# Widening the feed-forward tables and the transposed token rows from 65 to 128 partitions with zero padding

A Trainium2 kernel in raw Bass, reviewed for correctness before it was run.

## The reference

~~~python
import numpy as np
import jax
import jax.numpy as jnp
def _softmax(x, axis=-1):
    return jax.nn.softmax(x, axis=axis)
def _gelu(x):
    return jax.nn.gelu(x, approximate=True)
def _silu(x):
    return jax.nn.silu(x)
def _sigmoid(x):
    return jax.nn.sigmoid(x)
def _layernorm(x, axis=-1, eps=1e-05):
    m = jnp.mean(x, axis=axis, keepdims=True)
    v = jnp.var(x, axis=axis, keepdims=True)
    return (x - m) / jnp.sqrt(v + eps)
def _scatter_add(tgt, idx, src, axis=0):
    return tgt.at[idx].add(src)
def _segment_sum(src, seg, n):
    return jax.ops.segment_sum(src, seg, n)
kernel_name = 'mk_audio_tower_d1_tok_audfeat256_r4_3b5fea'
def setup_inputs(seed: int=0):
    np.random.seed(seed)
    _w = jnp.asarray
    def _rec_inputs():
        import jax
        import jax.numpy as jnp
        _rk = jax.random.key(seed)
        x = -0.000392918 + 0.999932 * jax.random.normal(jax.random.fold_in(_rk, 1), (4, 750, 128), jnp.float32)
        return x
    x = _rec_inputs()
    def _L0_tok_setup():
        import jax, jax.numpy as jnp
        from jax import lax
        import numpy as np
        BN_EPS = 0.001
        @jax.custom_vjp
        def ste_sign(x):
            return jnp.where(x >= 0, 1.0, -1.0).astype(x.dtype)
        def _ste_fwd(x):
            return (ste_sign(x), x)
        def _ste_bwd(x, g):
            return (g * (jnp.abs(x) <= 1.0).astype(g.dtype),)
        ste_sign.defvjp(_ste_fwd, _ste_bwd)
        key = jax.random.key(seed)
        ks = jax.random.split(key, 6)
        x = jax.random.normal(ks[0], (64, 512, 128), dtype=jnp.float32)
        kernel = jax.random.normal(ks[1], (3, 128, 64), dtype=jnp.float32) * 0.05
        bias = jax.random.normal(ks[2], (64,), dtype=jnp.float32) * 0.01
        beta = jax.random.normal(ks[3], (64,), dtype=jnp.float32) * 0.01
        moving_mean = jax.random.normal(ks[4], (64,), dtype=jnp.float32) * 0.1
        moving_var = jax.random.uniform(ks[5], (64,), dtype=jnp.float32) + 0.5
        return {'x': x, 'kernel': kernel, 'bias': bias, 'beta': beta, 'moving_mean': moving_mean, 'moving_var': moving_var}
    _L0_tok_all = _L0_tok_setup()
    _L0_tok_in = {k: v for k, v in _L0_tok_all.items() if k in ('kernel', 'bias', 'beta', 'moving_mean', 'moving_var')}
    del _L0_tok_all
    def _L0_attn_setup():
        import jax, jax.numpy as jnp
        import numpy as np
        B, N, D, H = (4, 256, 64, 8)
        key = jax.random.key(seed)
        k1, k2, k3 = jax.random.split(key, 3)
        x = jax.random.normal(k1, (B, N, D), dtype=jnp.float32)
        Wqkv = jax.random.normal(k2, (D, 3 * D * H), dtype=jnp.float32) * 0.02
        bqkv = jnp.zeros((3 * D * H,), dtype=jnp.float32)
        W0 = jax.random.normal(k3, (D * H, D), dtype=jnp.float32) * 0.02
        b0 = jnp.zeros((D,), dtype=jnp.float32)
        return {'x': x, 'Wqkv': Wqkv, 'bqkv': bqkv, 'W0': W0, 'b0': b0}
    _L0_attn_all = _L0_attn_setup()
    _L0_attn_in = {k: v for k, v in _L0_attn_all.items() if k in ('Wqkv', 'bqkv', 'W0', 'b0')}
    del _L0_attn_all
    def _L0_ffn_setup():
        import jax, jax.numpy as jnp
        import numpy as np
        INPUT_WIDTH = 64
        DEPTH = 7
        OUTPUT_WIDTH = 64
        N_NODES = 2 ** (DEPTH + 1) - 1
        key = jax.random.key(seed)
        k_x, k_w1, k_w2 = jax.random.split(key, 3)
        init1 = 1.0 / np.sqrt(INPUT_WIDTH)
        x = jax.random.normal(k_x, (2, 256, INPUT_WIDTH), dtype=jnp.float32)
        w1s = jax.random.uniform(k_w1, (N_NODES, INPUT_WIDTH), jnp.float32, -init1, init1)
        b1s = jnp.zeros((N_NODES,), jnp.float32)
        w2s = jax.random.uniform(k_w2, (N_NODES, INPUT_WIDTH, OUTPUT_WIDTH), jnp.float32, -init1, init1)
        b2s = jnp.zeros((N_NODES, OUTPUT_WIDTH), jnp.float32)
        return {'x': x, 'w1s': w1s, 'b1s': b1s, 'w2s': w2s, 'b2s': b2s}
    _L0_ffn_all = _L0_ffn_setup()
    _L0_ffn_in = {k: v for k, v in _L0_ffn_all.items() if k in ('w1s', 'b1s', 'w2s', 'b2s')}
    del _L0_ffn_all
    return {'x': x, 'L0_tok_kernel': _L0_tok_in['kernel'], 'L0_tok_bias': _L0_tok_in['bias'], 'L0_tok_beta': _L0_tok_in['beta'], 'L0_tok_moving_mean': _L0_tok_in['moving_mean'], 'L0_tok_moving_var': _L0_tok_in['moving_var'], 'L0_attn_Wqkv': _L0_attn_in['Wqkv'], 'L0_attn_bqkv': _L0_attn_in['bqkv'], 'L0_attn_W0': _L0_attn_in['W0'], 'L0_attn_b0': _L0_attn_in['b0'], 'L0_ffn_w1s': _L0_ffn_in['w1s'], 'L0_ffn_b1s': _L0_ffn_in['b1s'], 'L0_ffn_w2s': _L0_ffn_in['w2s'], 'L0_ffn_b2s': _L0_ffn_in['b2s']}
def reference(x, L0_tok_kernel, L0_tok_bias, L0_tok_beta, L0_tok_moving_mean, L0_tok_moving_var, L0_attn_Wqkv, L0_attn_bqkv, L0_attn_W0, L0_attn_b0, L0_ffn_w1s, L0_ffn_b1s, L0_ffn_w2s, L0_ffn_b2s):
    import jax
    import jax.numpy as jnp
    def _L0_tok_ref(x, kernel, bias, beta, moving_mean, moving_var):
        import jax, jax.numpy as jnp
        from jax import lax
        import numpy as np
        BN_EPS = 0.001
        @jax.custom_vjp
        def ste_sign(x):
            return jnp.where(x >= 0, 1.0, -1.0).astype(x.dtype)
        def _ste_fwd(x):
            return (ste_sign(x), x)
        def _ste_bwd(x, g):
            return (g * (jnp.abs(x) <= 1.0).astype(g.dtype),)
        ste_sign.defvjp(_ste_fwd, _ste_bwd)
        xq = ste_sign(x)
        kq = ste_sign(kernel)
        y = lax.conv_general_dilated(xq, kq, window_strides=(1,), padding='VALID', dimension_numbers=('NWC', 'WIO', 'NWC'))
        y = y + bias
        inv = lax.rsqrt(moving_var + BN_EPS)
        return (y - moving_mean) * inv + beta
    def _L0_attn_ref(x, Wqkv, bqkv, W0, b0):
        import jax, jax.numpy as jnp
        import numpy as np
        B, N, D, H = (4, 256, 64, 8)
        b, n, d = x.shape
        h = Wqkv.shape[1] // (3 * d)
        qkv = x @ Wqkv + bqkv
        q, k, v = jnp.reshape(qkv, (3, b, n, d, h))
        score = jnp.einsum('bnqh,btqh->bnth', q, k) * d ** (-0.5)
        attn = jax.nn.softmax(score, axis=1)
        av = jnp.einsum('bnnh,bnqh->bnqh', attn, v)
        out = av.reshape(b, n, d * h) @ W0 + b0
        return out
    def _L0_ffn_ref(x, w1s, b1s, w2s, b2s):
        import jax, jax.numpy as jnp
        import numpy as np
        INPUT_WIDTH = 64
        DEPTH = 7
        OUTPUT_WIDTH = 64
        N_NODES = 2 ** (DEPTH + 1) - 1
        B, S, D = x.shape
        flat_x = x.reshape(B * S, D)
        T = flat_x.shape[0]
        current = jnp.zeros((T,), dtype=jnp.int32)
        all_nodes = []
        all_logits = []
        for _ in range(DEPTH + 1):
            all_nodes.append(current)
            score = jnp.einsum('td,td->t', flat_x, w1s[current]) + b1s[current]
            all_logits.append(score)
            choice = ((jnp.sign(score) + 1.0) / 2.0).astype(jnp.int32)
            current = current * 2 + choice + 1
        logits = jnp.stack(all_logits, axis=1)
        path_weights = jax.nn.gelu(jnp.abs(logits), approximate=False)
        out = jnp.zeros((T, OUTPUT_WIDTH), dtype=x.dtype)
        for i in range(DEPTH + 1):
            nodes_i = all_nodes[i]
            t_i = jnp.einsum('td,tdo->to', flat_x, w2s[nodes_i]) + b2s[nodes_i]
            out = out + t_i * path_weights[:, i][:, None]
        return out.reshape(B, S, OUTPUT_WIDTH)
    h = _L0_tok_ref(x, L0_tok_kernel, L0_tok_bias, L0_tok_beta, L0_tok_moving_mean, L0_tok_moving_var)
    h = h + _L0_attn_ref(_layernorm(h, axis=-1), L0_attn_Wqkv, L0_attn_bqkv, L0_attn_W0, L0_attn_b0)
    h = h + _L0_ffn_ref(_layernorm(h, axis=-1), L0_ffn_w1s, L0_ffn_b1s, L0_ffn_w2s, L0_ffn_b2s)
    return h
_drawn_inputs = setup_inputs
def setup_inputs(seed=0):
    import zlib
    import numpy as np
    out = dict(_drawn_inputs(seed))
    spreads = {'L0_attn_bqkv': (0.0, 2.0),
     'L0_attn_b0': (0.0, 0.8),
     'L0_ffn_b1s': (0.0, 0.367),
     'L0_ffn_b2s': (0.0, 0.8)}
    factors = {'L0_tok_bias': 57.177,
     'L0_tok_beta': 50.571,
     'L0_tok_moving_mean': 8.0,
     'L0_attn_Wqkv': 64.0,
     'L0_attn_W0': 64.0}
    for name, (base, spread) in spreads.items():
        noise = np.random.default_rng([zlib.crc32(name.encode()), seed]).standard_normal(out[name].shape)
        drawn = base * np.exp(spread * noise) if base else spread * noise
        out[name] = jnp.asarray(drawn.astype(out[name].dtype))
    for name, factor in factors.items():
        out[name] = (out[name] * factor).astype(out[name].dtype)
    return out
~~~

## The kernel before

This version passed the check below.

Parts that the change does not touch are left out, as marked.

~~~python
from contextlib import ExitStack
import numpy as np
import concourse.bass as bass
from concourse import mybir
B, NIN, CIN = 4, 750, 128
TAPS, D = 3, 64
N = NIN - TAPS + 1
H = 8
NPAIR = H // 2
DEPTH = 8
NODES = 2 ** DEPTH - 1
LEAVES = 2 ** (DEPTH - 1)
P = 128
NT = -(-N // P)
START = [min(t * P, N - P) for t in range(NT)]
DUP = NT * P - N
TT = B * NT
XP = 125
XB = NIN // XP
T = B * N
NP3 = 250
QN = 3 * NP3
PAD = QN + 2
XW = T + 2
G = 32
OVG = 96
STAT = LEAVES * G
SLOTS = STAT + OVG * G
ST_TILES, OV_TILES = STAT // P, OVG * G // P
F_TILES = ST_TILES + OV_TILES
C_ONE, C_W, C_H, C_ID = D, D + 1, D + 1 + DEPTH, 2 * D + 1 + DEPTH
RW = C_ID + 1
BIG = 1 << 20
LN_EPS, BN_EPS = 1e-5, 1e-3
T01, T23, T45, T6 = 0, 4, 20, 84
LOWN = T6 + 64
def tower(nc, x, k_tok, bias, beta, mean, var, Wqkv, bqkv, W0, b0, w1s, b1s, w2s, b2s, rows, out):
    f32, f16, bf16, i32, u32 = (mybir.dt.float32, mybir.dt.float16, mybir.dt.bfloat16,
                                mybir.dt.int32, mybir.dt.uint32)
    ALU = mybir.AluOpType
    ACT = mybir.ActivationFunctionType
    X = mybir.AxisListType.X
    ctx = ExitStack()
    with ctx:
        def sb(name, shape, dt=f32):
            return ctx.enter_context(nc.sbuf_tensor(name, shape, dt))
        def sem(name):
            return ctx.enter_context(nc.semaphore(name))
        w7 = sb("w7", [D + 1, LEAVES * D])
        pool_a = sb("pool_a", [P, 13 * PAD])
        st = pool_a[:, 0:6 * 3 * PAD // 2].bitcast(f16).rearrange("p (r a h n) -> p r a h n", r=3, a=3, h=2)
        qst, kst = st[:, :, 0], st[:, :, 1:3]
        hl0 = 6 * 3 * PAD // 2
        hl = pool_a[:, hl0:hl0 + 4 * PAD].bitcast(f16).rearrange("p (r k s n) -> p r k s n", r=2, k=2, s=2)
        wlow = pool_a[0:D + 1, 0:(LOWN + 2) * D]
        xhT = sb("xhT", [P, XW], f16)
        wq = sb("wq", [P, 2, 3 * H * D], f16)
        q32 = sb("q32", [P, 2, PAD])
        k32 = sb("k32", [P, 2, PAD])
        qk = sb("qk", [P, NT * P])
        vT = sb("vT", [P, 8, PAD])
        avT = sb("avT", [P, NPAIR, NT * P])
        xrow = sb("xrow", [P, TT, RW])
        xT2 = sb("xT2", [D + 1, NT * P])
        lm = sb("lm", [P, 2, NT, 256])
        L, M = lm[:, 0], lm[:, 1]
        ML = sb("ML", [P, NT, 256])
        gt = sb("gt", [P, NT, LEAVES])
        m7 = sb("m7", [P, TT, LEAVES], bf16)
        run = sb("run", [P, NT + 1, LEAVES], bf16)
        xin = lm[0:XP].rearrange("p a t n -> p (a t n)")[:, 0:B * XB * CIN].rearrange(
            "p (j c) -> p j c", c=CIN)
        sgn = avT[0:XP].rearrange("p j n -> p (j n)")[:, 0:B * XB * CIN // 2].bitcast(bf16).rearrange(
            "p (j c) -> p j c", c=CIN)
        wst = vT[:].rearrange("p j n -> p (j n)")[:, 0:3 * H * D]
# ... lines 76 to 112 left out
        ogi = sb("ogi", [P, 2], i32)
        og = sb("og", [P, 1], bf16)
        endg = sb("endg", [P, 1])
        ovb = sb("ovb", [P, LEAVES], bf16)
        giota = sb("giota", [P, OVG])
        ind = sb("ind", [P, OVG], bf16)
        lami = sb("lami", [1, OVG], i32)
        act_f = sb("act_f", [1, OVG + 1])
        nact = sb("nact", [1, 1], i32)
        NX = 4
        xs = vT[:].rearrange("p j n -> p (j n)")[:, 0:NX * 4 * RW].rearrange("p (r t c) -> p r t c", r=NX, t=4)
        z0 = NX * 4 * RW
        wy = vT[:].rearrange("p j n -> p (j n)")[:, z0:z0 + 2 * DEPTH * D].rearrange("p (r c) -> p r c", r=2)
        yv = vT[:].rearrange("p j n -> p (j n)")[:, z0 + 2 * DEPTH * D:z0 + 4 * DEPTH * D].rearrange(
            "p (r c) -> p r c", r=2)
        xsT = avT[0:D + 1].rearrange("p j n -> p (j n)")[:, 0:3 * 512].rearrange("p (r c) -> p r c", r=3)
        NO = 8
        yo = lm[:].rearrange("p a t n -> p (a t n)")[:, 0:NO * D].rearrange("p (r c) -> p r c", r=NO)
        S = [ctx.enter_context(nc.psum_tensor(f"S{i}", [P, 1024], f32)) for i in range(3)]
        U = ctx.enter_context(nc.psum_tensor("U", [P, 1024], f32))
        U_D = 1000
        NY = 6
        def y_bank(n):
            return ([S[1], S[2], U][n // 2 % 3])[:, 512 * (n % 2):512 * (n % 2) + 512]
        def banks(k):
            return k + 3 * max(0, k - ST_TILES)
        (s_par, s_w, s_bq, s_w0, s_w1, s_b1, s_tab, s_low, s_fill, s_id, s_seg) = [
            sem(n) for n in ("params_in", "wqkv_in", "bq_in", "w0_in", "w1_in",
                             "b1_in", "table_in", "low_table_in", "rows_filled", "consts_ready", "scatter_done")]
        (s_sgn, s_xtp, s_xtc, s_cv, s_h, s_sum, s_rs, s_xn, s_hi, s_xhl, s_xhp, s_xhT, s_wq, s_bn, s_kq, s_w1p,
         s_w1c, s_hb) = [sem(n) for n in (
            "signs", "x_blocks_T", "x_blocks_copied", "conv_done", "h_ready", "ln_sums", "ln_rstd", "ln_x",
            "x_hi", "x_lo", "xhat_T", "xhat_copied", "wq_split", "bn_ready", "kq_ready", "w1_T", "w1_copied",
            "h_plus_b0")]
        (s_uf, s_ue, s_score, s_max, s_exp, s_qc, s_kc, s_lo, s_prod, s_av) = [sem(n) for n in (
            "unit_filled", "unit_emptied", "scores", "maxima", "exps", "qk_hi_q", "qk_hi_k", "qk_lo", "qk_prod",
            "av_ready")]
        s_xin = [sem(f"x_in{b}") for b in range(B)]
        s_xsr = [sem(f"rows_in{r}") for r in range(NX)]
        s_outr = [sem(f"out_written{r}") for r in range(NO)]
        s_st = [sem(f"stacks_in{r}") for r in range(3)]
        (s_ex1, s_ex2, s_at, s_h2, s_c2, s_ss2, s_xh2, s_ml, s_lg, s_m7, s_rk, s_gelu) = [sem(n) for n in (
            "diag_shifted", "diag_exp", "at_ready", "h2_ready", "ln2_squares", "ln2_sumsq", "xhat2_ready",
            "masked_logits", "path_logits", "leaf_masks", "ranks", "gelu_done")]
        (s_cnt, s_og, s_pre, s_ind, s_lam, s_goff, s_slot, s_abs, s_ovb) = [sem(n) for n in (
            "leaf_counts", "leaf_groups", "group_prefix", "group_index", "group_leaf", "group_offsets", "slots",
            "abs_logits", "ovb")]
        (s_xp, s_xc, s_y, s_yv, s_wy, s_yo) = [sem(n) for n in (
            "xs_T", "xsT_copied", "y_ready", "y_moved", "weighted", "rows_out")]
        vs, ps_, as_ = sem("vector_step"), sem("pool_step"), sem("scalar_step")
        def chain(engine, s):
            n = [0]
            def link(ins):
                n[0] += 1
                ins.then_inc(s, 1)
                engine.wait_ge(s, n[0])
            return link
        def extras(u):
            b, ph = u // NPAIR - 1, u % NPAIR
            if b < 0:
                return []
            return [[("bc", b, 0), ("bc", b, 1), ("bc", b, 2)], [("bc", b, 3), ("o", b, 0)],
                    [("t", b, 0), ("l", b, 0), ("l", b, 1)], [None, None, ("r", b, 0)]][ph]
        NU = B * NPAIR
        AHEAD = 2
        units = [(k, w, 0) for w in range(AHEAD) for k in "qkv"]
        for u in range(NU + NPAIR):
            if u < NU and u + AHEAD < NU:
                units += [(k, u + AHEAD, 0) for k in "qkv"]
            if u + AHEAD == NU:
                units.append(("d", NU - 1, 0))
            units += [e for e in extras(u) if e]
# ... lines 185 to 187 left out
        def routing(b, eng, ops, link):
            eng.wait_ge(s_ue, unit_no[("l", b, 1)] + 1)
            if b >= 1:
                eng.wait_ge(s_lg, b)
# ... lines 192 to 212 left out
        def _(sp):
# ... lines 214 to 220 left out
            sp.dma_start(wst[0:D, :], Wqkv).then_inc(s_w, 16)
            sp.dma_start(wst[D:P, :], Wqkv).then_inc(s_w, 16)
            for a in range(2):
                sp.dma_start(bqn[a * D:(a + 1) * D], bqkv.rearrange("(g d h) -> d g h", g=3, d=D)).then_inc(s_bq, 16)
            w0v = W0.rearrange("(d j a) o -> a d j o", j=NPAIR, a=2)
            for a in range(2):
                sp.dma_start(w0p[a * D:(a + 1) * D, :, :], w0v[a]).then_inc(s_w0, 16)
            sp.dma_start(w1n[:, 0, :], w1s[0:P, :]).then_inc(s_w1, 16)
            sp.dma_start(w1n[0:NODES - P, 1, :], w1s[P:NODES, :]).then_inc(s_w1, 16)
            sp.dma_start(w1T[D:D + 1, 0:NODES], b1s.unsqueeze(0)).then_inc(s_b1, 16)
            sp.wait_ge(s_id, 1)
            sp.dma_start(rows.rearrange("(t p) c -> p t c", p=P),
                         xrow[:, 0:1, :].to_broadcast([P, F_TILES, RW])).then_inc(s_fill, 16)
            wv = w2s.rearrange("n d o -> d n o")
            sp.dma_start(w7[0:D, :].rearrange("p (n o) -> p n o", o=D), wv[:, LEAVES - 1:, :]).then_inc(s_tab, 16)
            sp.dma_start(w7[D:D + 1, :].rearrange("p (n o) -> p n o", o=D),
                         b2s[LEAVES - 1:, :].unsqueeze(0)).then_inc(s_tab, 16)
            for w in range(NU):
                r, c = w % 3, w % 2
                sp.wait_ge(s_lo, 2 * w + 2)
                if w >= 3:
                    sp.wait_ge(s_score, 2 * NT * (w - 2))
                for a in range(2):
                    src = slice(a * D, (a + 1) * D)
                    for half_ in range(2):
                        dst = slice(half_ * D, (half_ + 1) * D)
                        sp.dma_start(qst[dst, r, a, 0:QN], hl[src, c, 0, half_, 0:QN]).then_inc(s_st[r], 16)
                        sp.dma_start(kst[dst, r, :, a, 0:QN], hl[src, c, 1, :, 0:QN]).then_inc(s_st[r], 16)
            sp.wait_ge(s_score, 2 * NT * NU)
            tv = wlow.rearrange("p (e o) -> p e o", o=D)
            bv = b2s.unsqueeze(0)
            for rows_, src in ((slice(0, D), wv), (slice(D, D + 1), bv)):
                for lv, e0 in ((0, T01), (2, T23), (4, T45)):
                    n = 2 ** lv
                    dst = tv[rows_, e0:e0 + 4 * n, :].rearrange("p (e c s) o -> p e c s o", c=2, s=2)
                    for c in range(2):
                        sp.dma_start(dst[:, :, c, 0, :], src[:, n - 1:2 * n - 1, :]).then_inc(s_low, 16)
                        sp.dma_start(dst[:, :, c, 1, :], src[:, 2 * n - 1 + c:4 * n - 1:2, :]).then_inc(s_low, 16)
                sp.dma_start(tv[rows_, T6:T6 + 64, :], src[:, 63:127, :]).then_inc(s_low, 16)
            rv = rows.rearrange("(t p) c -> p t c", p=P)
            sp.wait_ge(s_seg, 16 * TT)
            def load_rows(k):
                if k >= NX:
                    for t in range(4 * (k - NX), 4 * (k - NX) + 4):
                        sp.wait_ge(s_outr[t % NO], 16 * (t // NO + 1))
                sp.dma_start(xs[:, k % NX], rv[:, 4 * k:4 * k + 4, :]).then_inc(s_xsr[k % NX], 16)
            for k in range(ST_TILES // 4):
                load_rows(k)
# ... lines 269 to 279 left out
        def _(pool):
# ... lines 281 to 294 left out
            link(gp.memset(sel[D:P, 1:2], 1.0))
            gp.affine_select(out=valid[:, NT - 1:NT], in_=valid[:, NT - 1:NT], compare_op=ALU.is_ge, fill=0.0,
                             base=-DUP, pattern=[[0, 1]], channel_multiplier=1)
            gp.tensor_copy(idb[:], idf[:])
            gp.tensor_copy(idh[:], idf[:])
            gp.affine_select(out=tri_i[:], in_=tri[:], compare_op=ALU.is_ge, fill=0.0, base=0,
                             pattern=[[1, P]], channel_multiplier=-1)
            link(gp.affine_select(out=tri[:], in_=tri[:], compare_op=ALU.is_gt, fill=0.0, base=0,
                                  pattern=[[1, P]], channel_multiplier=-1))
            gp.iota(giota[:], pattern=[[1, OVG]], base=0, channel_multiplier=0, allow_small_or_imprecise_dtypes=True)
            for lv in range(DEPTH - 1):
                gp.memset(pw2[:, lv:lv + 1], float(2 ** (DEPTH - 2 - lv)))
            link(gp.memset(xrow[:, 0, C_ID:C_ID + 1].bitcast(i32), BIG))
            link(gp.memset(w1T[D:D + 1, NODES:256], 0.0))
            pool.sem_inc(s_id, 1)
            pool.wait_ge(s_par, 16 * 6)
            link(gp.tensor_scalar(bnA[:], par[:, 3, :], BN_EPS, 1.0, ALU.add, ALU.mult))
            link(gp.tensor_tensor(bnA[:], bnA[:], half[:], ALU.pow))
            link(gp.tensor_tensor(bnC[:], par[:, 0, :], par[:, 2, :], ALU.subtract))
            link(gp.tensor_tensor(bnC[:], bnC[:], bnA[:], ALU.mult))
            link(gp.tensor_tensor(bnC[:], bnC[:], par[:, 1, :], ALU.add))
            gp.tensor_scalar(bnA[:], bnA[:], 4.0, 0.0, ALU.mult, ALU.add).then_inc(s_bn, 1)
            pool.wait_ge(s_fill, 16)
            for t in range(TT):
                b, j = divmod(t, NT)
                gp.iota(xrow[:, t, C_ID:C_ID + 1].bitcast(i32), pattern=[[0, 1]], base=b * N + START[j],
                        channel_multiplier=1)
            link(gp.memset(xrow[:, :, C_ONE:C_ONE + 1], 1.0))
            for b in range(B):
                bt = slice(b * NT, (b + 1) * NT)
                pool.wait_ge(s_sum, b + 1)
                link(gp.tensor_scalar(ln1[:, 2, :], ln1[:, 1, :], 1.0 / D, LN_EPS, ALU.mult, ALU.add))
                gp.tensor_tensor(ln1[:, 3, :], ln1[:, 2, :], half[:, 0:NT], ALU.pow).then_inc(s_rs, 1)
                pool.wait_ge(s_hi, b + 1)
                gp.tensor_tensor(xhl[:, :, 1, :], sq[:], xhl[:, :, 0, :], ALU.subtract).then_inc(s_xhl, 1)
                gp.tensor_tensor(xrow[:, bt, C_H:C_ID], xrow[:, bt, C_H:C_ID],
                                 par[:, 4:5, :].to_broadcast([P, NT, D]), ALU.add).then_inc(s_hb, 1)
            def qk_lo(w):
                c = w % 2
                for n, (src, s_c) in enumerate(((q32, s_qc), (k32, s_kc))):
                    pool.wait_ge(s_c, w + 1)
                    gp.tensor_tensor(hl[:, c, n, 1, 0:QN], src[:, c, 0:QN], hl[:, c, n, 0, 0:QN],
                                     ALU.subtract).then_inc(s_lo, 1)
                if w >= 1:
                    pool.wait_ge(s_uf, diag_unit(w - 1) + 1)
                gp.tensor_tensor(qk[:, 0:N], q32[:, c, 0:N], k32[:, c, 0:N], ALU.mult).then_inc(s_prod, 1)
            def ln2_squares(b):
                pool.wait_ge(s_h2, b + 1)
                bt = slice(b * NT, (b + 1) * NT)
                link(gp.tensor_scalar(ln2[:, 2, :], ln2[:, 0, :], -1.0 / D, 0.0, ALU.mult, ALU.add))
# ... lines 345 to 347 left out
            def ln2_x(b):
                pool.wait_ge(s_ss2, b + 1)
                bt = slice(b * NT, (b + 1) * NT)
                link(gp.tensor_scalar(ln2[:, 2, :], ln2[:, 1, :], 1.0 / D, LN_EPS, ALU.mult, ALU.add))
                link(gp.tensor_tensor(ln2[:, 3, :], ln2[:, 2, :], half[:, 0:NT], ALU.pow))
                gp.tensor_tensor(xrow[:, bt, 0:D], cent[:],
                                 ln2[:, 3, :].unsqueeze(2).to_broadcast([P, NT, D]), ALU.mult).then_inc(s_xh2, 1)
            for w in range(AHEAD):
                qk_lo(w)
            for u in range(NU + NPAIR):
                b, ph = u // NPAIR - 1, u % NPAIR
                if 0 <= b < B - 1 and ph == 3:
                    routing(b, pool, gp, link)
                if u + AHEAD < NU:
                    qk_lo(u + AHEAD)
                if b >= 0 and ph == 1:
                    ln2_squares(b)
                    ln2_x(b)
            pool.wait_ge(s_slot, 1)
            pool.wait_ge(s_gelu, 1)
            for t in range(TT):
                gp.indirect_dma_start(rows, bass.IndirectOffsetOnAxis(slot[:, t:t + 1].bitcast(u32), 0),
                                      xrow[:, t, :], None, bounds_check=SLOTS - 1,
                                      oob_is_err=False).then_inc(s_seg, 16)
            outf = out.rearrange("b n o -> (b n) o")
            pool.wait_ge(s_goff, 1)
            groups = pool.value_load(nact[0:1, 0:1], min_val=0, max_val=OVG)
            def rows_out(k):
                pool.wait_ge(s_yo, k + 1)
                ids = xs[:, (k // 4) % NX, k % 4, C_ID:C_ID + 1]
                gp.indirect_dma_start(outf, bass.IndirectOffsetOnAxis(ids.bitcast(u32), 0), yo[:, k % NO, :], None,
                                      bounds_check=T - 1, oob_is_err=False).then_inc(s_outr[k % NO], 16)
            for k in range(ST_TILES):
                rows_out(k)
            for k in range(ST_TILES, F_TILES):
                with pool.If(groups > 4 * (k - ST_TILES)):
                    rows_out(k)
        @block.tensor
        def _(pe):
# ... lines 387 to 427 left out
            def fill(unit):
                if unit_no[unit]:
                    pe.wait_ge(s_ue, unit_no[unit])
            def project(kind, w):
                b, j = divmod(w, NPAIR)
# ... lines 433 to 439 left out
                if kind == "v" and w >= 1:
                    last = diagonal(w - 1)
                last.then_inc(s_uf, 1)
            def diagonal(w):
                pe.wait_ge(s_prod, w + 1)
# ... lines 445 to 448 left out
            def broadcast(b, j):
# ... lines 450 to 452 left out
                for t in range(NT):
                    for a in range(2):
                        for hd in range(2):
                            i = hd * NT + t
                            last = mm(U[hd * D:(hd + 1) * D, t * P:(t + 1) * P],
                                      ath[:, a, j, i:i + 1].to_broadcast([P, D]), idh[:],
                                      start=(a == 0), stop=(a == 1))
                last.then_inc(s_uf, 1)
            def out_proj(b):
                if b == 0:
# ... lines 463 to 465 left out
                for t in range(NT):
                    for j in range(NPAIR):
                        last = mm(U[:, t * D:(t + 1) * D], avT[:, j, t * P:(t + 1) * P], w0p[:, j, :],
                                  start=(j == 0), stop=(j == NPAIR - 1))
                last.then_inc(s_uf, 1)
            def x2_T(b):
                pe.wait_ge(s_xh2, b + 1)
                fill(("t", b, 0))
                for t in range(NT):
                    last = nc.tensor.transpose(U[0:D + 1, t * P:(t + 1) * P], xrow[:, b * NT + t, 0:D + 1], idf[:])
                last.then_inc(s_uf, 1)
            def logits(b, n):
                fill(("l", b, n))
# ... lines 479 to 481 left out
                for t in range(3):
                    last = mm(U[:, t * 256:(t + 1) * 256], xT2[:, (3 * n + t) * P:(3 * n + t + 1) * P], w1T[:],
                              start=True, stop=True)
                last.then_inc(s_uf, 1)
            def ranks(b):
                pe.wait_ge(s_m7, b + 1)
                fill(("r", b, 0))
                for t in range(NT):
                    mm(U[:, t * P:(t + 1) * P], tri[:], m7[:, b * NT + t, :], start=True, stop=False)
                    last = mm(U[:, t * P:(t + 1) * P], ones[:], run[:, t, :], start=False, stop=True)
                last.then_inc(s_uf, 1)
            def extra(u, n):
                es = extras(u)
# ... lines 495 to 507 left out
            def scores(u, i):
# ... lines 509 to 514 left out
                for a in range(2):
                    for c0, c1 in ((0, 512), (512, N)):
                        last = mm(S[n % 3][:, c0:c1], kst[:, u % 3, a, hd, START[t]:START[t] + P],
                                  qst[:, u % 3, hd, c0:c1], start=(a == 0), stop=(a == 1))
                last.then_inc(s_score, 1)
            pe.wait_ge(s_xhT, B)
            pe.wait_ge(s_wq, 1)
            pe.wait_ge(s_w1c, 1)
            for w in range(AHEAD):
                for kind in "qkv":
                    project(kind, w)
            for u in range(NU + NPAIR):
                for i in range(2 * NT):
                    if u < NU:
                        scores(u, i)
                    if i in (1, 3, 5) and u + AHEAD < NU:
                        project("qkv"[i // 2], u + AHEAD)
                    if i == 5 and u + AHEAD == NU:
                        fill(("d", NU - 1, 0))
                        diagonal(NU - 1).then_inc(s_uf, 1)
                    if i in (7, 9, 11):
                        extra(u, (i - 7) // 2)
            pe.wait_ge(s_m7, B)
            pe.wait_ge(s_ue, len(units))
            mm(U[:, 0:1], run[:, NT, :], ones[:, 0:1], start=True, stop=True).then_inc(s_cnt, 1)
            pe.wait_ge(s_og, 1)
            mm(U[:, 128:256], og[:].to_broadcast([P, P]), tri[:], start=True, stop=True)
            mm(U[:, 256:257], tri_i[:], og[:], start=True, stop=True).then_inc(s_pre, 1)
            pe.wait_ge(s_ind, 1)
            mm(U[0:32, 512:512 + OVG], ones[:, 0:32], ind[:], start=True, stop=True).then_inc(s_lam, 1)
            tv = wlow.rearrange("p (e o) -> p e o", o=D)
            pe.wait_ge(s_tab, 16 * 2)
            pe.wait_ge(s_low, 16 * 26)
            def xs_T(m):
                pe.wait_ge(s_xsr[m % NX], 16 * (m // NX + 1))
                if m >= 2:
                    pe.wait_ge(s_xc, m - 1)
                for t in range(4):
                    last = nc.tensor.transpose(S[0][0:D + 1, 512 * (m % 2) + t * P:512 * (m % 2) + (t + 1) * P],
                                               xs[:, m % NX, t, 0:D + 1], idf[:])
                last.then_inc(s_xp, 1)
            def tile_ready(k):
                if k % 4 == 0:
                    pe.wait_ge(s_xc, k // 4 + 1)
            def bank_ready(n):
                if n >= ST_TILES + NY:
                    pe.wait_ge(s_yv, n - NY - ST_TILES + 1)
                elif n >= NY:
                    pe.wait_ge(s_wy, n - NY + 1)
            def tile_products(k):
                tile_ready(k)
# ... lines 566 to 573 left out
                for g in range(4):
                    gs = slice(G * g, G * (g + 1))
                    last = mm(y[gs, 7, :], xk[:, gs], w7[:, (4 * k + g) * D:(4 * k + g + 1) * D],
                              start=True, stop=True)
                last.then_inc(s_y, 1)
            def overflow_products(k):
                kk = k - ST_TILES
# ... lines 581 to 584 left out
                for g in range(4):
# ... lines 586 to 593 left out
                    mm(y[:, 7 * D:8 * D], xg, w7[:, bass.ds(leaves[g] * D, D)],
                       start=True, stop=True).then_inc(s_y, 1)
            pe.wait_ge(s_goff, 1)
            xs_T(0)
# ... lines 598 to 608 left out
        def _(act):
            sc_ = nc.scalar
            act.wait_ge(s_w1p, 1)
            sc_.copy(w1T[0:D, 0:NODES], U[0:D, 0:NODES])
            act.wait_ge(s_id, 1)
            sc_.mul(w1T[0:D, NODES:256], idf[0:D, 0:1], 0.0).then_inc(s_w1c, 1)
            def x_copy(b):
                act.wait_ge(s_xtp, b + 1)
                if b >= 2:
                    act.wait_ge(s_cv, b - 1)
                xp = S[0][:, 512 * (b % 2):512 * (b % 2) + 384].bitcast(bf16).rearrange("p (j n) -> p j n", j=XB)
                sc_.copy(xT[:, b % 2, :].rearrange("p (j n) -> p j n", j=XB), xp[:, :, 0:XP]).then_inc(s_xtc, 1)
            x_copy(0)
            x_copy(1)
            for b in range(B):
                act.wait_ge(s_xn, b + 1)
                if b >= 1:
                    act.wait_ge(s_xhp, b)
                sc_.copy(xhl[:, :, 0, :], sq[:]).then_inc(s_hi, 1)
                if b + 2 < B:
                    x_copy(b + 2)
                act.wait_ge(s_xhp, b + 1)
                xp = S[2][:, 512 * (b % 2):512 * (b % 2) + 384].bitcast(f16)
                sc_.copy(xhT[:, b * N:b * N + START[-1]], xp[:, 0:START[-1]])
                sc_.copy(xhT[:, b * N + START[-1]:(b + 1) * N], xp[:, (NT - 1) * P:]).then_inc(s_xhT, 1)
            def diag_copy(w):
                b, j = divmod(w, NPAIR)
                if b >= 2 and j == 0:
                    act.wait_ge(s_ex1, b - 1)
                return sc_.copy(dg[:, b % 2, j, :], U[:, U_D:U_D + 2 * NT])
            def qkv_out(kind, w):
                b, j = divmod(w, NPAIR)
                if w == 0:
                    act.wait_ge(s_bn, 2)
                act.wait_ge(s_uf, unit_no[(kind, w, 0)] + 1)
                if kind != "v" and w >= 2:
                    act.wait_ge(s_prod, w - 1)
                if kind == "v" and w >= 8:
                    act.wait_ge(s_av, w - 7)
                dst = {"q": q32[:, w % 2, 0:QN], "k": k32[:, w % 2, 0:QN], "v": vT[:, w % 8, 0:QN]}[kind]
                base = "qkv".index(kind) * T + b * N
# ... lines 650 to 658 left out
            def exps(u, i):
                n = 2 * NT * u + i
                b, j = divmod(u, NPAIR)
                act.wait_ge(s_max, n + 1)
                if i == 0 and j == 0 and b >= 2:
                    act.wait_ge(s_at, b - 1)
                sc_.activation(S[n % 3][:, 0:N], S[n % 3][:, 0:N], ACT.Exp, bias=nm[:, b % 2, j, i:i + 1],
                               accum_out=sm[:, b % 2, j, i:i + 1]).then_inc(s_exp, 1)
            def diag_exp(b):
                act.wait_ge(s_ex1, b + 1)
                sc_.activation(at[:, b % 2], at[:, b % 2], ACT.Exp).then_inc(s_ex2, 1)
            def extra(u, n):
                es = extras(u)
# ... lines 672 to 674 left out
                if kind == "t":
                    act.wait_ge(s_uf, unit_no[("t", b, 0)] + 1)
                    sc_.copy(xT2[:], U[0:D + 1, 0:NT * P]).then_inc(s_ue, 1)
                elif kind == "l":
                    act.wait_ge(s_uf, unit_no[("l", b, k)] + 1)
                    if b >= 1 and k == 0:
                        act.wait_ge(s_m7, b)
                    sc_.copy(L[:, 3 * k:3 * k + 3, :].rearrange("p t n -> p (t n)"),
                             U[:, 0:768]).then_inc(s_ue, 1)
            for w in range(AHEAD):
                for kind in "qkv":
                    qkv_out(kind, w)
            for u in range(NU + NPAIR):
                for i in range(2 * NT):
                    if u < NU:
                        exps(u, i)
                    if i in (0, 2, 4) and u + AHEAD < NU:
                        qkv_out("qkv"[i // 2], u + AHEAD)
                    if i == 4 and u + AHEAD == NU:
                        act.wait_ge(s_uf, unit_no[("d", NU - 1, 0)] + 1)
                        diag_copy(NU - 1).then_inc(s_ue, 1)
                    if i == 2 and u % NPAIR == 0 and u >= NPAIR:
                        diag_exp(u // NPAIR - 1)
                    if i in (6, 8, 10):
                        extra(u, (i - 6) // 2)
            act.wait_ge(s_abs, 1)
            sc_.activation(xrow[:, :, C_W:C_H], lg[:], ACT.Gelu).then_inc(s_gelu, 1)
            def xs_copy(m):
                act.wait_ge(s_xp, m + 1)
                if m >= 3:
                    act.wait_ge(s_y, banks(4 * (m - 2)))
                sc_.copy(xsT[:, m % 3, :], S[0][0:D + 1, 512 * (m % 2):512 * (m % 2) + 512]).then_inc(s_xc, 1)
            for m in range(ST_TILES // 4):
                xs_copy(m)
            act.wait_ge(s_goff, 1)
            groups = act.value_load(nact[0:1, 0:1], min_val=0, max_val=OVG)
            for k in range(ST_TILES, F_TILES):
                with act.If(groups > 4 * (k - ST_TILES)):
                    if k % 4 == 0:
                        xs_copy(k // 4)
                    if k >= ST_TILES + 2:
                        act.wait_ge(s_wy, k - 1)
                    for g in range(4):
                        act.wait_ge(s_y, banks(k) + g + 1)
                        sc_.copy(yv[g * G:(g + 1) * G, k % 2, :], y_bank(banks(k) + g)[0:G, :]).then_inc(s_yv, 1)
        @block.vector
        def _(dve):
# ... lines 722 to 771 left out
            def hi_cast(kind, w):
                n = "qk".index(kind)
                dve.wait_ge(s_ue, unit_no[(kind, w, 0)] + 1)
                if w >= 2:
                    dve.wait_ge(s_st[(w - 2) % 3], 16 * 8 * ((w - 2) // 3 + 1))
                v.tensor_copy(hl[:, w % 2, n, 0, 0:QN], (q32, k32)[n][:, w % 2, 0:QN]).then_inc((s_qc, s_kc)[n], 1)
            def maxima(u, i):
                n = 2 * NT * u + i
                b, j = divmod(u, NPAIR)
                dve.wait_ge(s_score, n + 1)
                v.tensor_reduce(nm[:, b % 2, j, i:i + 1], S[n % 3][:, 0:N], X, ALU.max, negate=True).then_inc(s_max, 1)
            def diag_weights(b):
# ... lines 784 to 787 left out
            def diag_scale(b):
                dve.wait_ge(s_ex2, b + 1)
                link(v.tensor_tensor(at[:, b % 2], at[:, b % 2], sm[:, b % 2], ALU.mult))
                if b >= 1:
                    dve.wait_ge(s_uf, unit_no[("bc", b - 1, NPAIR - 1)] + 1)
                link(v.tensor_copy(ath[:, 0], at[:, b % 2]))
                v.tensor_tensor(ath[:, 1], at[:, b % 2], ath[:, 0], ALU.subtract).then_inc(s_at, 1)
            def extra(u, n):
# ... lines 796 to 800 left out
                if kind == "bc":
                    dve.wait_ge(s_uf, unit_no[("bc", b, k)] + 1)
                    if b >= 1 and k == 0:
                        dve.wait_ge(s_uf, unit_no[("o", b - 1, 0)] + 1)
                    c = START[-1]
                    e = (NT - 1) * P
                    vt = vT[:, (NPAIR * b + k) % 8, :]
                    v.tensor_tensor(avT[:, k, 0:e], vt[:, 0:e], U[:, 0:e], ALU.mult)
                    v.tensor_tensor(avT[:, k, e:], vt[:, c:N], U[:, e:NT * P], ALU.mult).then_inc(s_av, 1)
                    dve.wait_ge(s_av, NPAIR * b + k + 1)
                    dve.sem_inc(s_ue, 1)
                elif kind == "o":
                    dve.wait_ge(s_uf, unit_no[("o", b, 0)] + 1)
                    dve.wait_ge(s_hb, b + 1)
                    hv = xrow[:, bt, C_H:C_ID]
                    v.tensor_tensor(hv, U[:, 0:NT * D].rearrange("p (t d) -> p t d", t=NT), hv,
                                    ALU.add).then_inc(s_ue, 1)
                    dve.wait_ge(s_ue, unit_no[("o", b, 0)] + 1)
                    v.tensor_reduce(ln2[:, 0, :], hv, X, ALU.add).then_inc(s_h2, 1)
                elif kind == "r":
                    dve.wait_ge(s_uf, unit_no[("r", b, 0)] + 1)
                    rm = ML[:, :, 0:LEAVES]
                    v.tensor_tensor(rm, U[:, 0:NT * P].rearrange("p (t n) -> p t n", t=NT), m7[:, bt, :],
                                    ALU.mult).then_inc(s_ue, 1)
                    dve.wait_ge(s_ue, unit_no[("r", b, 0)] + 1)
                    v.tensor_reduce(rank[:, bt], rm, X, ALU.add).then_inc(s_rk, 1)
            def ln2_sumsq(b):
# ... lines 828 to 895 left out
            link(v.tensor_copy(nact[:], act_f[:, OVG:OVG + 1]))
            v.tensor_scalar(lami[:], U[0:1, 512:512 + OVG], float(LEAVES - 1), None, ALU.min).then_inc(s_goff, 1)
            def tile_out(k):
                xk = xs[:, (k // 4) % NX, k % 4, :]
                wk = xk[:, C_W:C_H]
                if k < ST_TILES:
                    y = y_bank(k)
                    dve.wait_ge(s_y, k + 1)
                else:
                    y = yv[:, k % 2, :]
                    dve.wait_ge(s_yv, 4 * (k - ST_TILES + 1))
                v.tensor_tensor(wy[:, k % 2].rearrange("p (l o) -> p l o", o=D), y.rearrange("p (l o) -> p l o", o=D),
                                wk.unsqueeze(2).to_broadcast([P, DEPTH, D]), ALU.mult).then_inc(s_wy, 1)
                if k >= NO:
                    dve.wait_ge(s_outr[k % NO], 16 * (k // NO))
                dve.wait_ge(s_wy, k + 1)
                o = yo[:, k % NO, :]
                link(v.tensor_reduce(o, wy[:, k % 2].rearrange("p (l o) -> p o l", o=D), X, ALU.add))
                v.tensor_tensor(o, o, xk[:, C_H:C_ID], ALU.add).then_inc(s_yo, 1)
            for k in range(ST_TILES):
                if k % 4 == 0:
# ... lines 917 to 925 left out
_INS = ["x", "L0_tok_kernel", "L0_tok_bias", "L0_tok_beta", "L0_tok_moving_mean", "L0_tok_moving_var",
        "L0_attn_Wqkv", "L0_attn_bqkv", "L0_attn_W0", "L0_attn_b0", "L0_ffn_w1s", "L0_ffn_b1s",
        "L0_ffn_w2s", "L0_ffn_b2s"]
def kernel(**inputs):
# ... lines 930 to 934 left out
    for name in _INS:
        a = np.ascontiguousarray(inputs[name])
        arrays[f"in_{name}"] = a
        args.append(nc.dram_tensor(f"in_{name}", a.shape, _mybir.dt.from_np(a.dtype), kind="ExternalInput").ap())
    rows = nc.dram_tensor("sorted_rows", (SLOTS, RW), _mybir.dt.float32).ap()
    out = nc.dram_tensor("out_0", (B, N, D), _mybir.dt.float32, kind="ExternalOutput").ap()
# ... lines 941 to 944 left out
~~~

## The change

The feed-forward products contracted over 65 partitions: 64 features plus a row of ones against the bias. This version makes `w7`, `wlow` and `xsT` full 128-partition operands so that each product contracts over the whole array. Pool zeroes partitions 64 to 127 of each operand. The bias row and the ones row are then written over partition 64, and two new semaphores, `s_z7` and `s_zl`, order the zeroing with the DMAs, the ScalarE copies and the matmuls.

~~~diff
--- before.py
+++ after.py
@@ -45,15 +45,15 @@
         def sb(name, shape, dt=f32):
             return ctx.enter_context(nc.sbuf_tensor(name, shape, dt))
         def sem(name):
             return ctx.enter_context(nc.semaphore(name))
-        w7 = sb("w7", [D + 1, LEAVES * D])
+        w7 = sb("w7", [P, LEAVES * D])
         pool_a = sb("pool_a", [P, 13 * PAD])
         st = pool_a[:, 0:6 * 3 * PAD // 2].bitcast(f16).rearrange("p (r a h n) -> p r a h n", r=3, a=3, h=2)
         qst, kst = st[:, :, 0], st[:, :, 1:3]
         hl0 = 6 * 3 * PAD // 2
         hl = pool_a[:, hl0:hl0 + 4 * PAD].bitcast(f16).rearrange("p (r k s n) -> p r k s n", r=2, k=2, s=2)
-        wlow = pool_a[0:D + 1, 0:(LOWN + 2) * D]
+        wlow = pool_a[:, 0:(LOWN + 2) * D]
         xhT = sb("xhT", [P, XW], f16)
         wq = sb("wq", [P, 2, 3 * H * D], f16)
         q32 = sb("q32", [P, 2, PAD])
         k32 = sb("k32", [P, 2, PAD])
@@ -124,9 +124,9 @@
         z0 = NX * 4 * RW
         wy = vT[:].rearrange("p j n -> p (j n)")[:, z0:z0 + 2 * DEPTH * D].rearrange("p (r c) -> p r c", r=2)
         yv = vT[:].rearrange("p j n -> p (j n)")[:, z0 + 2 * DEPTH * D:z0 + 4 * DEPTH * D].rearrange(
             "p (r c) -> p r c", r=2)
-        xsT = avT[0:D + 1].rearrange("p j n -> p (j n)")[:, 0:3 * 512].rearrange("p (r c) -> p r c", r=3)
+        xsT = avT[:].rearrange("p j n -> p (j n)")[:, 0:3 * 512].rearrange("p (r c) -> p r c", r=3)
         NO = 8
         yo = lm[:].rearrange("p a t n -> p (a t n)")[:, 0:NO * D].rearrange("p (r c) -> p r c", r=NO)
         S = [ctx.enter_context(nc.psum_tensor(f"S{i}", [P, 1024], f32)) for i in range(3)]
         U = ctx.enter_context(nc.psum_tensor("U", [P, 1024], f32))
@@ -156,10 +156,10 @@
             "masked_logits", "path_logits", "leaf_masks", "ranks", "gelu_done")]
         (s_cnt, s_og, s_pre, s_ind, s_lam, s_goff, s_slot, s_abs, s_ovb) = [sem(n) for n in (
             "leaf_counts", "leaf_groups", "group_prefix", "group_index", "group_leaf", "group_offsets", "slots",
             "abs_logits", "ovb")]
-        (s_xp, s_xc, s_y, s_yv, s_wy, s_yo) = [sem(n) for n in (
-            "xs_T", "xsT_copied", "y_ready", "y_moved", "weighted", "rows_out")]
+        (s_z7, s_zl, s_xp, s_xc, s_y, s_yv, s_wy, s_yo) = [sem(n) for n in (
+            "w7_zeros", "low_zeros", "xs_T", "xsT_copied", "y_ready", "y_moved", "weighted", "rows_out")]
         vs, ps_, as_ = sem("vector_step"), sem("pool_step"), sem("scalar_step")
         def chain(engine, s):
             n = [0]
             def link(ins):
@@ -232,8 +232,9 @@
             sp.dma_start(rows.rearrange("(t p) c -> p t c", p=P),
                          xrow[:, 0:1, :].to_broadcast([P, F_TILES, RW])).then_inc(s_fill, 16)
             wv = w2s.rearrange("n d o -> d n o")
             sp.dma_start(w7[0:D, :].rearrange("p (n o) -> p n o", o=D), wv[:, LEAVES - 1:, :]).then_inc(s_tab, 16)
+            sp.wait_ge(s_z7, 1)
             sp.dma_start(w7[D:D + 1, :].rearrange("p (n o) -> p n o", o=D),
                          b2s[LEAVES - 1:, :].unsqueeze(0)).then_inc(s_tab, 16)
             for w in range(NU):
                 r, c = w % 3, w % 2
@@ -249,8 +250,10 @@
             sp.wait_ge(s_score, 2 * NT * NU)
             tv = wlow.rearrange("p (e o) -> p e o", o=D)
             bv = b2s.unsqueeze(0)
             for rows_, src in ((slice(0, D), wv), (slice(D, D + 1), bv)):
+                if src is bv:
+                    sp.wait_ge(s_zl, 1)
                 for lv, e0 in ((0, T01), (2, T23), (4, T45)):
                     n = 2 ** lv
                     dst = tv[rows_, e0:e0 + 4 * n, :].rearrange("p (e c s) o -> p e c s o", c=2, s=2)
                     for c in range(2):
@@ -306,8 +309,9 @@
                 gp.memset(pw2[:, lv:lv + 1], float(2 ** (DEPTH - 2 - lv)))
             link(gp.memset(xrow[:, 0, C_ID:C_ID + 1].bitcast(i32), BIG))
             link(gp.memset(w1T[D:D + 1, NODES:256], 0.0))
             pool.sem_inc(s_id, 1)
+            gp.memset(w7[D:P, :], 0.0).then_inc(s_z7, 1)
             pool.wait_ge(s_par, 16 * 6)
             link(gp.tensor_scalar(bnA[:], par[:, 3, :], BN_EPS, 1.0, ALU.add, ALU.mult))
             link(gp.tensor_tensor(bnA[:], bnA[:], half[:], ALU.pow))
             link(gp.tensor_tensor(bnC[:], par[:, 0, :], par[:, 2, :], ALU.subtract))
@@ -362,8 +366,12 @@
                     qk_lo(u + AHEAD)
                 if b >= 0 and ph == 1:
                     ln2_squares(b)
                     ln2_x(b)
+            pool.wait_ge(s_score, 2 * NT * NU)
+            gp.memset(wlow[D:P, :], 0.0).then_inc(s_zl, 1)
+            pool.wait_ge(s_uf, unit_no[("o", B - 1, 0)] + 1)
+            gp.memset(xsT[D:P], 0.0).then_inc(s_zl, 1)
             pool.wait_ge(s_slot, 1)
             pool.wait_ge(s_gelu, 1)
             for t in range(TT):
                 gp.indirect_dma_start(rows, bass.IndirectOffsetOnAxis(slot[:, t:t + 1].bitcast(u32), 0),
@@ -543,9 +551,10 @@
             pe.wait_ge(s_ind, 1)
             mm(U[0:32, 512:512 + OVG], ones[:, 0:32], ind[:], start=True, stop=True).then_inc(s_lam, 1)
             tv = wlow.rearrange("p (e o) -> p e o", o=D)
             pe.wait_ge(s_tab, 16 * 2)
-            pe.wait_ge(s_low, 16 * 26)
+            pe.wait_ge(s_low, 16 * 14)
+            pe.wait_ge(s_zl, 2)
             def xs_T(m):
                 pe.wait_ge(s_xsr[m % NX], 16 * (m // NX + 1))
                 if m >= 2:
                     pe.wait_ge(s_xc, m - 1)
@@ -698,13 +707,14 @@
                     if i in (6, 8, 10):
                         extra(u, (i - 6) // 2)
             act.wait_ge(s_abs, 1)
             sc_.activation(xrow[:, :, C_W:C_H], lg[:], ACT.Gelu).then_inc(s_gelu, 1)
+            act.wait_ge(s_zl, 2)
             def xs_copy(m):
                 act.wait_ge(s_xp, m + 1)
                 if m >= 3:
                     act.wait_ge(s_y, banks(4 * (m - 2)))
-                sc_.copy(xsT[:, m % 3, :], S[0][0:D + 1, 512 * (m % 2):512 * (m % 2) + 512]).then_inc(s_xc, 1)
+                sc_.copy(xsT[0:D + 1, m % 3, :], S[0][0:D + 1, 512 * (m % 2):512 * (m % 2) + 512]).then_inc(s_xc, 1)
             for m in range(ST_TILES // 4):
                 xs_copy(m)
             act.wait_ge(s_goff, 1)
             groups = act.value_load(nact[0:1, 0:1], min_val=0, max_val=OVG)
~~~

## The check

The check is the build for the chip, then a run in the instruction-level simulator with its race detector on. The run must end, and the outputs must be finite and agree with the reference within bounds. The ways it can end:

A. it passes
B. a data race: two accesses to the same memory (SBUF, PSUM or DRAM) that nothing orders, a PSUM bank conflict among them
C. a semaphore race: a wait that different increments can meet, or an increment or clear that is not ordered with a wait and can change what the wait sees
D. deadlock or hang: instructions wait on each other for ever, whether the build finds the cycle, the simulator stops, or the run times out
E. NaN or inf turns up in an output or on the way
F. wrong values: finite, but they differ from the reference by more than the check allows
G. a read of memory that was never written or still holds another tile's data, or an access out of bounds
H. the build refuses the kernel: no space, an operand or instruction that the hardware rules do not allow, or a check of the builder such as low-precision accumulation
I. the chip stops the program with an error

## The review, before the run

**Low-table count, `s_low`.** SP loads the table in `for rows_, src in ((slice(0, D), wv), (slice(D, D + 1), bv))`. Each pass has three levels, two values of `c` and two DMAs, which is 12, plus one for `T6`, making 13. Two passes give 26 DMAs and a final value of 416. The change adds a wait inside the loop and removes no DMA. PE's wait nevertheless goes from `16 * 26` to `pe.wait_ge(s_low, 16 * 14)`, which is 224.

At 224, any 14 of the 26 loads may have finished. At least one bias load is in that set, and the other 12 loads may be outstanding. If loads complete in issue order, the outstanding ones are the last 12 bias loads into partition 64 of `wlow`. The Trainium skill's page "DMA: Bandwidth & Descriptors" says that completions on one queue are not FIFO and that partial counts on a shared semaphore identify no transfer.

No other wait makes this one definite. `pe.wait_ge(s_zl, 2)` covers only Pool's memsets. `s_xsr` counts row loads that SP issues later, and PE waits for it only after this wait. `s_goff` comes from DVE. PE then reads all of `wlow` in the tile products.

In practice the loads have probably landed by then, because routing, the scatter and the row loads come between, so the values may well be right. The wait is still ambiguous. The wait can be met by different increments. The rest of this kernel waits for the full total of a group of DMAs (`s_par`, `s_tab`, `s_seg`) or uses one semaphore per slot (`s_xsr`, `s_outr`, `s_st`). This line is the exception and deserves the least trust.

**`w7`.** Pool zeroes `w7[D:P, :]` and increments `s_z7`. SP waits for that before the bias-row DMA, and PE waits for `s_tab` at 32, the full total. The weight DMA touches partitions 0 to 63 only. This is safe, and the zero rows reach PE in order through SP. `s_z7` depends on nothing that SP does after `s_id`, so there is no cycle.

**`wlow` over `pool_a`.** It covers columns 0 to 9600 of 9776 and overlaps `st` and `hl`. Pool waits for `s_score` at 2·6·16 = 192 before the memset. By then the scores have read every stack. The stack DMAs have read `hl`, DVE's casts were ordered through `s_qc` and `s_kc`, and Pool's own writes went through `s_lo`. The weight loads use partitions 0 to 63, disjoint from the memset. The bias loads follow `sp.wait_ge(s_zl, 1)`, and `src is bv` is true only in the second pass.

**`xsT` over `avT`.** Pool waits for `unit_no[("o", B - 1, 0)] + 1` on `s_uf`, so the last output projection has read `avT`, and DVE's writes precede it through `s_av`. ScalarE waits for `s_zl` at 2 before `xs_copy` writes partitions 0 to 64. Partitions 65 to 127 stay zero in every ring slot.

**`s_zl` itself.** Two increments come from one in-order engine. The waits for 1 and 2 are the counting pattern used throughout.

**Deadlock.** SP now waits for Pool in the middle of the low table. Pool gets there after `ln2_x(3)`, which needs PE, DVE and ScalarE but nothing later from SP. Pool's scatter follows, and SP's `s_seg` wait follows that. There is no cycle.

**Space, shapes and numerics.** SBUF is reserved on all partitions whatever the height, so `w7` costs nothing more. Both operands grow to 128 partitions together. The memsets start at partition 64 and span 64. The padding is zero in both operands, so the sums do not change and no unwritten memory enters the contraction. The semaphores total about 90.

The detector should object where the short count is waited on. The alternative is that it credits the first 14 loads and reports the `wlow` read instead.

A 7%, B 34%, C 52%, D 2%, E 1%, F 1%, G 2%, H 1%, I 0%.

Forecast: C.

## The result

The version failed with a data race.

~~~text
RaceCondition: Serialization hazard (Pool instruction with Q7 core 0 writing SBUF partitions 64-79 then Pool instruction with Q7 core 4 writing SBUF partitions 64-79): the earlier instruction is Pool instruction #33 and engine Pool is only synchronized with Pool instructions through #32 when the current instruction issues; two Q7 cores both reading, or both writing, the same 16 SBUF partitions at the same time can corrupt data and hang the Pool engine (seen on trn2 hardware). Make the Pool engine wait for the earlier instruction's completion before it issues the current one.
Earlier instruction:
I-516 :  PL Memset out=[dt.float32@w7_set+524288:[[8192, 64], [1, 8192]]] mode=Const constant=0  update:S[w7_zeros]++1
Current instruction:
I-518 :  PL TensorScalarPtr wait:S[params_in]>=96 out=[dt.float32@bnA_set:[[64, 128], [1, 64]]] in=[dt.float32@par_set+192:[[320, 128], [1, 64]], 0.001, 1] op0=AluOpType.add reverse0=False op1=AluOpType.mult reverse1=False apply_transpose=False is_tensor_scalar_addr=False is_scalar_tensor_tensor=False is_tensor_tensor_scan=False negate_second_output=False  update:S[pool_step]++1
~~~

## The repair

A later version passed the same check. Against the failing version:

~~~diff
--- before.py
+++ after.py
@@ -304,26 +304,28 @@
                              pattern=[[1, P]], channel_multiplier=-1)
             link(gp.affine_select(out=tri[:], in_=tri[:], compare_op=ALU.is_gt, fill=0.0, base=0,
                                   pattern=[[1, P]], channel_multiplier=-1))
             gp.iota(giota[:], pattern=[[1, OVG]], base=0, channel_multiplier=0, allow_small_or_imprecise_dtypes=True)
             for lv in range(DEPTH - 1):
                 gp.memset(pw2[:, lv:lv + 1], float(2 ** (DEPTH - 2 - lv)))
             link(gp.memset(xrow[:, 0, C_ID:C_ID + 1].bitcast(i32), BIG))
             link(gp.memset(w1T[D:D + 1, NODES:256], 0.0))
             pool.sem_inc(s_id, 1)
-            gp.memset(w7[D:P, :], 0.0).then_inc(s_z7, 1)
             pool.wait_ge(s_par, 16 * 6)
             link(gp.tensor_scalar(bnA[:], par[:, 3, :], BN_EPS, 1.0, ALU.add, ALU.mult))
             link(gp.tensor_tensor(bnA[:], bnA[:], half[:], ALU.pow))
             link(gp.tensor_tensor(bnC[:], par[:, 0, :], par[:, 2, :], ALU.subtract))
             link(gp.tensor_tensor(bnC[:], bnC[:], bnA[:], ALU.mult))
             link(gp.tensor_tensor(bnC[:], bnC[:], par[:, 1, :], ALU.add))
             gp.tensor_scalar(bnA[:], bnA[:], 4.0, 0.0, ALU.mult, ALU.add).then_inc(s_bn, 1)
+            pool.wait_ge(s_bn, 1)
+            link(gp.memset(w7[D:P, :], 0.0))
+            pool.sem_inc(s_z7, 1)
             pool.wait_ge(s_fill, 16)
             for t in range(TT):
                 b, j = divmod(t, NT)
                 gp.iota(xrow[:, t, C_ID:C_ID + 1].bitcast(i32), pattern=[[0, 1]], base=b * N + START[j],
                         channel_multiplier=1)
             link(gp.memset(xrow[:, :, C_ONE:C_ONE + 1], 1.0))
             for b in range(B):
                 bt = slice(b * NT, (b + 1) * NT)
                 pool.wait_ge(s_sum, b + 1)
@@ -362,21 +364,24 @@
                 b, ph = u // NPAIR - 1, u % NPAIR
                 if 0 <= b < B - 1 and ph == 3:
                     routing(b, pool, gp, link)
                 if u + AHEAD < NU:
                     qk_lo(u + AHEAD)
                 if b >= 0 and ph == 1:
                     ln2_squares(b)
                     ln2_x(b)
             pool.wait_ge(s_score, 2 * NT * NU)
-            gp.memset(wlow[D:P, :], 0.0).then_inc(s_zl, 1)
+            pool.wait_ge(s_xh2, B)
+            link(gp.memset(wlow[D:P, :], 0.0))
+            pool.sem_inc(s_zl, 1)
             pool.wait_ge(s_uf, unit_no[("o", B - 1, 0)] + 1)
-            gp.memset(xsT[D:P], 0.0).then_inc(s_zl, 1)
+            link(gp.memset(xsT[D:P], 0.0))
+            pool.sem_inc(s_zl, 1)
             pool.wait_ge(s_slot, 1)
             pool.wait_ge(s_gelu, 1)
             for t in range(TT):
                 gp.indirect_dma_start(rows, bass.IndirectOffsetOnAxis(slot[:, t:t + 1].bitcast(u32), 0),
                                       xrow[:, t, :], None, bounds_check=SLOTS - 1,
                                       oob_is_err=False).then_inc(s_seg, 16)
             outf = out.rearrange("b n o -> (b n) o")
             pool.wait_ge(s_goff, 1)
             groups = pool.value_load(nact[0:1, 0:1], min_val=0, max_val=OVG)
@@ -546,19 +551,19 @@
             pe.wait_ge(s_ue, len(units))
             mm(U[:, 0:1], run[:, NT, :], ones[:, 0:1], start=True, stop=True).then_inc(s_cnt, 1)
             pe.wait_ge(s_og, 1)
             mm(U[:, 128:256], og[:].to_broadcast([P, P]), tri[:], start=True, stop=True)
             mm(U[:, 256:257], tri_i[:], og[:], start=True, stop=True).then_inc(s_pre, 1)
             pe.wait_ge(s_ind, 1)
             mm(U[0:32, 512:512 + OVG], ones[:, 0:32], ind[:], start=True, stop=True).then_inc(s_lam, 1)
             tv = wlow.rearrange("p (e o) -> p e o", o=D)
             pe.wait_ge(s_tab, 16 * 2)
-            pe.wait_ge(s_low, 16 * 14)
+            pe.wait_ge(s_low, 16 * 26)
             pe.wait_ge(s_zl, 2)
             def xs_T(m):
                 pe.wait_ge(s_xsr[m % NX], 16 * (m // NX + 1))
                 if m >= 2:
                     pe.wait_ge(s_xc, m - 1)
                 for t in range(4):
                     last = nc.tensor.transpose(S[0][0:D + 1, 512 * (m % 2) + t * P:512 * (m % 2) + (t + 1) * P],
                                                xs[:, m % NX, t, 0:D + 1], idf[:])
                 last.then_inc(s_xp, 1)
~~~

## Which parts matter

Each of these was run through the same check:

- only the part of the repair at lines 313 to 313 (from `gp.memset(w7[D:P, :], 0.0).then_inc(s_z7, 1)`) of the failing version: deadlocked ("DeadlockException: Deadlock detected! / simulate(): machine quiescent with 58 timeline(s) still parked — deadlock: /   core 0 I-10863: parked on SemWait { wait: SyncWait { sync_type: semaphore, id: 131, ant_name: Some("scores"), wait_mode: sem_ge_imm, wait_value: Some(1), wait_reg: None }, receive_overhead_ns: 7 }")
- the repair without its part at lines 321 to 321 (from `pool.wait_ge(s_fill, 16)`) of the failing version: deadlocked ("DeadlockException: Deadlock detected! / simulate(): machine quiescent with 58 timeline(s) still parked — deadlock: /   core 0 I-10868: parked on SemWait { wait: SyncWait { sync_type: semaphore, id: 131, ant_name: Some("scores"), wait_mode: sem_ge_imm, wait_value: Some(1), wait_reg: None }, receive_overhead_ns: 7 }")
- the repair without its part at lines 555 to 555 (from `pe.wait_ge(s_low, 16 * 14)`) of the failing version: failed with a semaphore race ("SemaphoreRace: PE (I-3517) waits for semaphore $107 low_table_in >= 224, which can be met by SP (I-234) (incremented it to 16), SP (I-235) (incremented it to 32), SP (I-236) (incremented it to 48), SP (I-237) (incremented it to 64), SP (I-238) (incremented it to 80), SP (I-239) (incremented it to 96), SP (I-240) (incremented it to 112), SP (I-241) (incremented it to 128), SP (I-242) (incremented it to 144), SP (I-243) (incremented it to 160), SP (I-244) (incremented it to 176), SP (I-245) (incremented it to 192), SP (I-246) (incremented it to 208), SP (I")
- only the part of the repair at lines 321 to 321 (from `pool.wait_ge(s_fill, 16)`) of the failing version: failed with a data race, as before
- only the part of the repair at lines 371 to 373 (from `gp.memset(wlow[D:P, :], 0.0).then_inc(s_zl, 1)`) of the failing version: failed with a data race, as before
- only the part of the repair at lines 555 to 555 (from `pe.wait_ge(s_low, 16 * 14)`) of the failing version: failed with a data race, as before

## Why

**The fault.** Three statements in Pool's stream cause it, in this order:

- `gp.memset(w7[D:P, :], 0.0).then_inc(s_z7, 1)`
- `pool.wait_ge(s_par, 16 * 6)`
- `link(gp.tensor_scalar(bnA[:], par[:, 3, :], BN_EPS, 1.0, ALU.add, ALU.mult))`

The memset increments `s_z7`, but only SP waits for `s_z7`. Pool's own wait, `params_in >= 96`, concerns DMAs. The last completion Pool waited for is the linked memset of `w1T`, just before. So Pool may issue the `bnA` instruction while the `w7` memset is running.

The two write different tensors. What overlaps is the partitions. In the message the memset output starts at 524288 with a row of 8192, and 524288 / 8192 = 64, over 64 partitions. The tool gives partitions 64-79 of that instruction to Q7 core 0. The `bnA` instruction starts at partition 0 and covers 128, and there the tool gives partitions 64-79 to core 4. Two cores could then write the same 16 partitions at once. The memset has 8192 elements per partition against 64 for `bnA`, so it is the long one.

**The repair of this fault.** It takes the parts at lines 313 and 321 together. The memset moves below the batch-norm arithmetic and is fenced on both sides. `pool.wait_ge(s_bn, 1)` comes before it, for the last `bnA` write. `link(gp.memset(w7[D:P, :], 0.0))` waits for its completion, and `pool.sem_inc(s_z7, 1)` follows. This is a real ordering on completion, so it cures the hazard.

The runs agree. With line 321 alone the unfenced memset stays, and the run fails with a data race as before. With line 313 alone, or with the repair minus line 321, nothing increments `s_z7`, and both runs deadlock. In SP's code `sp.wait_ge(s_z7, 1)` stands before the loop that loads the `qst` and `kst` stacks. SP therefore never issues those loads, PE's scores never come, and a wait for `scores >= 1` stays parked. That value matches the first trip of DVE's `maxima`.

Fencing the memset in place, with `link(...)` and then `pool.sem_inc(s_z7, 1)`, should also remove this report (not run).

**A second, separate fault.** `pe.wait_ge(s_low, 16 * 14)` has no part in the data race: changing it alone leaves the data race. Yet it is wrong. The repair without it fails with a semaphore race on `low_table_in >= 224`. The two passes issue 26 DMAs, so `16 * 26` is the full count.

**Lines 371 to 373.** Alone they leave the data race. No run shows the repair without them. By the same reasoning the added wait is needed: the last `ln2_x` write to `xrow` starts at partition 0, its completion signals `s_xh2`, and the `wlow` memset that follows starts at partition 64. The wait on `s_score` does not cover that write, because `ln2_x(3)` runs at u = 17, after the last scores at u = 15. `pool.wait_ge(s_xh2, B)` closes the gap. Whether the checker would have reported it, and whether the links after the two memsets are needed, is not settled (not run).

## On a chip

Probably yes: the tool message says that two Q7 cores writing the same 16 partitions at once can corrupt data and hang the Pool engine, "seen on trn2 hardware". The Trainium skill's page "GPSIMD Engine Reference" supports the missing order, since it says that consecutive Pool instructions are no barrier between the cores. That page gives partitions 64-79 to core 4; that core 0 serves them for an instruction starting at partition 64 rests on the tool message alone. No chip run of this kernel is shown, and the overlap needs the parameters to have landed while the memset still runs.

## The review in hindsight

The review missed the reported fault. On `w7` it wrote "This is safe, and the zero rows reach PE in order through SP." It checked the readers of `w7` in other engines, and did not discuss Pool's own next instruction. On `s_zl` its phrase "one in-order engine" concerned the order of the two increments, which no run faults, and did not address the eight cores inside Pool.

The printed code held the clues. The new memset starts at partition 64, has no `link`, and is followed by a write to all of `bnA` behind a wait on DMAs only. The older printed Pool memsets that start at partition 64, `sel[D:P, 1:2]` and `w1T[D:D + 1, NODES:256]`, are both linked, and the instruction just before the latter is linked too. The exact assignment of cores to partitions appears only in the tool message.

The suspicion about `s_low` was correct. The run of the repair without line 555 gives the semaphore race that the review forecast. It was a second fault behind the Pool hazard, so C was the wrong letter for the first failure. The chance given to B rested on the `wlow` loads, a different place.

## What to carry to other kernels

When a Pool instruction is added on a partition range that starts elsewhere than its neighbours', check that Pool itself waits for completion on both sides, even if the tensors differ. A semaphore that only another engine waits for does not by itself make Pool wait for its own earlier instruction. When an operation moves together with its increment, keep both halves of the change: a wait whose only increment is gone stops everything behind it. For a semaphore shared by many DMAs in flight together, wait for their full total.
